# A change to a kernel

A Trainium2 kernel in Tile for eight cores. Each change is traced through the code before it is run; then its result is given, and at the end why.

## The inputs

From the reference program:

~~~python
kernel_name = 'mk_xattn_ffn_d1_seqx_r4_4d04ca'
~~~

The reference program's inputs, by name, type and shape, before any split over the cores:

~~~text
x: bfloat16 [8, 512, 256]
ctx_1024: bfloat16 [8, 512, 256]
L0_xattn_wq_w: bfloat16 [256, 256]
L0_xattn_wq_b: bfloat16 [256]
L0_xattn_wk_w: bfloat16 [256, 256]
L0_xattn_wk_b: bfloat16 [256]
L0_xattn_wv_w: bfloat16 [256, 256]
L0_xattn_wv_b: bfloat16 [256]
L0_xattn_wo_w: bfloat16 [256, 256]
L0_xattn_wo_b: bfloat16 [256]
L0_ffn_router_w: bfloat16 [8, 256]
L0_ffn_w1: bfloat16 [8, 256, 1024]
L0_ffn_w2: bfloat16 [8, 1024, 256]
~~~

## The kernel

This version passes the check below.

~~~python
import concourse.tile as tile
import concourse.bass as bass
from concourse import libnrt, mybir
F32 = mybir.dt.float32
BF = mybir.dt.bfloat16
I32 = mybir.dt.int32
U32 = mybir.dt.uint32
I16 = mybir.dt.int16
AF = mybir.ActivationFunctionType
ALU = mybir.AluOpType
AX = mybir.AxisListType
PA = libnrt.PhysicalAddress
ALL8 = ("core_a", "core_b", "hbm")
def input_shard_spec():
    return {"x": (ALL8, None, None), "ctx_1024": (ALL8, None, None)}
def kernel(tc, ins, outs):
    nc = tc.nc
    out = outs[0]
    x_d = ins["x"]
    c_d = ins["ctx_1024"]
    with (
        tc.sbuf_pool(name="const", bufs=1) as cp,
        tc.sbuf_pool(name="work", bufs=1) as wp,
        tc.psum_pool(name="ps", bufs=1) as ps,
    ):
        E = mybir.EngineType
        x_sb = cp.tile([128, 4, 256], BF, name="x_sb")
        c_sb = cp.tile([128, 4, 256], BF, name="c_sb")
        wsb = {nm: cp.tile([128, 2, 256], BF, name=nm + "_sb") for nm in ("wk", "wq", "wv", "wo")}
        def load_x(eng, dst, src, i):
            eng.dma_start(out=dst[:, 2 * i:2 * i + 2, :],
                          in_=src[0, i * 256:(i + 1) * 256, :].rearrange("(p a) d -> p a d", p=128))
        def load_w(eng, nm):
            eng.dma_start(out=wsb[nm][:], in_=ins[f"L0_xattn_{nm}_w"].rearrange("(a p) d -> p a d", p=128))
        load_x(nc.sync, x_sb, x_d, 0)
        load_x(nc.scalar, c_sb, c_d, 0)
        load_w(nc.sync, "wk")
        load_x(nc.scalar, c_sb, c_d, 1)
        load_w(nc.sync, "wq")
        nc.scalar.preload_act_table_set("natural_log_exp_and_others")
        ones = cp.tile([128, 128], BF, name="ones")
        nc.vector.memset(ones[:], 1.0)
        zeros = cp.tile([128, 512], BF, name="zeros")
        nc.vector.memset(zeros[:], 0.0)
        ident = cp.tile([128, 128], BF, name="ident")
        nc.gpsimd.affine_select(out=ident[:], in_=ones[:], pattern=[[-1, 128]], compare_op=ALU.is_equal,
                                fill=0.0, base=0, channel_multiplier=1)
        brow = cp.tile([1, 2, 256], BF, name="brow")
        bvo = cp.tile([128, 2, 256], BF, name="bvo")
        for i, nm in ((1, "wk"), (0, "wq")):
            nc.gpsimd.dma_start(out=brow[:, i, :], in_=ins[f"L0_xattn_{nm}_b"][None, :])
        load_x(nc.sync, x_sb, x_d, 1)
        load_w(nc.sync, "wv")
        load_w(nc.sync, "wo")
        for i, nm in ((2, "wv"), (3, "wo")):
            nc.sync.dma_start(out=bvo[:, i - 2, :], in_=ins[f"L0_xattn_{nm}_b"][None, :].broadcast_to([128, 256]))
        r_sb = cp.tile([8, 256], BF, name="r_sb")
        nc.sync.dma_start(out=r_sb[:], in_=ins["L0_ffn_router_w"][:, :])
        w1_sb = cp.tile([128, 8, 2, 1024], BF, name="w1_sb")
        w2_sb = cp.tile([128, 8, 8, 256], BF, name="w2_sb")
        def load_experts():
            for e in range(8):
                nc.sync.dma_start(out=w1_sb[:, e], in_=ins["L0_ffn_w1"][e].rearrange("(c p) h -> p c h", p=128))
                nc.sync.dma_start(out=w2_sb[:, e], in_=ins["L0_ffn_w2"][e].rearrange("(m p) d -> p m d", p=128))
        hm0 = cp.tile([128, 8], F32, name="hm0")
        hmask = cp.tile([128, 8], F32, name="hmask")
        nc.gpsimd.affine_select(out=hm0[:], in_=ones[:, 0:8], pattern=[[-16, 8]], compare_op=ALU.is_ge,
                                fill=0.0, base=0, channel_multiplier=1)
        nc.gpsimd.affine_select(out=hmask[:], in_=hm0[:], pattern=[[16, 8]], compare_op=ALU.is_ge,
                                fill=0.0, base=15, channel_multiplier=-1)
        epst = cp.tile([128, 1], F32, name="epst")
        nc.vector.memset(epst[:], 1e-5)
        v_aug = cp.tile([128, 4, 16, 17], BF, name="v_aug")
        nc.gpsimd.memset(v_aug[:, :, :, 16:17], 1.0)
        mone = cp.tile([128, 2], F32, name="mone")
        nc.gpsimd.memset(mone[:], -1.0)
        euler = cp.tile([128, 8], F32, name="euler")
        nc.gpsimd.memset(euler[:], 2.718281828459045)
        gatew = cp.tile([128, 8], F32, name="gatew")
        nc.gpsimd.memset(gatew[:, 0:2], 1.0)
        nc.gpsimd.memset(gatew[:, 2:8], 1e-9)
        mhalf = cp.tile([128, 2], F32, name="mhalf")
        nc.gpsimd.memset(mhalf[:], -0.5)
        triu = cp.tile([128, 128], BF, name="triu")
        nc.gpsimd.affine_select(out=triu[:], in_=ones[:], pattern=[[1, 128]], compare_op=ALU.is_gt,
                                fill=0.0, base=0, channel_multiplier=-1)
        iota0 = cp.tile([128, 512], I16, name="iota0")
        nc.gpsimd.iota(iota0[:], [[1, 512]], base=0, channel_multiplier=0, allow_small_or_imprecise_dtypes=True)
        iota8 = cp.tile([128, 8], F32, name="iota8")
        nc.gpsimd.iota(iota8[:], [[1, 8]], base=0, channel_multiplier=0, allow_small_or_imprecise_dtypes=True)
        ys = [cp.tile([128, 2, 256], BF, name=f"ys{i}") for i in range(4)]
        xsall = [cp.tile([128, 2, 768], BF, name=f"xsall{i}") for i in range(2)]
        for i in range(4):
            nc.gpsimd.memset(ys[i][:], 0.0)
        for i in range(2):
            nc.gpsimd.memset(xsall[i][:, :, 512:768], 0.0)
        def bank(shape, dt, name):
            return ps.tile(shape, dt, name=name, tag="b", bufs=3)
        def big(shape, dt, name):
            return ps.tile(shape, dt, name=name, tag="sc", bufs=2)
        def ln_stats(src):
            st = wp.tile([128, 2, 6], F32, name="st", bufs=2)
            mv = wp.tile([128, 2, 2], F32, name="mv", bufs=2)
            for a in range(2):
                nc.vector.bn_stats(out=st[:, a, :], in_=src[a])
            for a in range(2):
                nc.vector.bn_aggr(out=mv[:, a, :], in_=st[:, a, :])
            return mv
        def ln_rstd(mv, on_act, rs=None):
            if rs is None:
                rs = wp.tile([128, 2], F32, name="rs0", bufs=2)
            if on_act:
                nc.scalar.activation(rs[:], mv[:, :, 1], AF.Ln, bias=epst[:])
                nc.scalar.activation(rs[:], rs[:], AF.Exp, scale=-0.5)
            else:
                nc.vector.tensor_scalar(out=rs[:], in0=mv[:, :, 1], scalar1=1e-5, scalar2=None, op0=ALU.add)
                nc.gpsimd.tensor_tensor(out=rs[:], in0=rs[:], in1=mhalf[:], op=ALU.pow)
            return rs
        def ln_apply(src, mv, rs):
            xn = wp.tile([128, 2, 256], BF, name="xn", bufs=3)
            for a in range(2):
                nc.vector.tensor_scalar(out=xn[:, a, :], in0=src[a], scalar1=mv[:, a, 0:1], scalar2=rs[:, a:a + 1],
                                        op0=ALU.subtract, op1=ALU.mult)
            return xn
        def transpose_pair(src):
            p = bank([128, 2, 256], BF, "tpp")
            transpose_into(p, src)
            return p
        def transpose_into(p, src):
            for a in range(2):
                for c in range(2):
                    nc.tensor.transpose(p[:, c, a * 128:(a + 1) * 128], src[:, a, c * 128:(c + 1) * 128], ident[:])
        wT = {}
        def transpose_weight(nm, on_act=False):
            p = transpose_pair(wsb[nm])
            wT[nm] = cp.tile([128, 2, 256], BF, name=nm + "T")
            if on_act:
                nc.scalar.copy(wT[nm][:], p[:])
            else:
                nc.vector.tensor_copy(wT[nm][:], p[:])
        cT = cp.tile([128, 2, 512], BF, name="cT")
        kT = cp.tile([128, 2, 512], BF, name="kT")
        kz = cp.tile([128, 16, 512], BF, name="kz")
        xnT = cp.tile([128, 2, 512], BF, name="xnT")
        qT = cp.tile([128, 2, 512], BF, name="qT")
        bcol = cp.tile([128, 4], F32, name="bcol")
        rT = cp.tile([128, 2, 8], BF, name="rT")
        res = cp.tile([128, 4, 256], BF, name="res")
        def make_c(i, on_act):
            p = transpose_pair(c_sb[:, 2 * i:2 * i + 2, :])
            if on_act:
                nc.scalar.copy(cT[:, :, i * 256:(i + 1) * 256], p[:])
            else:
                nc.vector.tensor_copy(cT[:, :, i * 256:(i + 1) * 256], p[:])
        def make_bcol():
            bcp = bank([128, 4], F32, "bcp")
            for i in range(2):
                for c in range(2):
                    nc.tensor.matmul(bcp[:, 2 * i + c:2 * i + c + 1], lhsT=brow[0:1, i, c * 128:(c + 1) * 128],
                                     rhs=ones[0:1, 0:1], start=True, stop=True)
            nc.vector.tensor_copy(bcol[:], bcp[:])
        def make_k(G, on_act):
            kp = bank([128, 512], F32, "kp")
            for c in range(2):
                nc.tensor.matmul(kp[:], lhsT=wT["wk"][:, c, G * 128:(G + 1) * 128], rhs=cT[:, c, :],
                                 start=c == 0, stop=c == 1)
            if on_act:
                nc.scalar.activation(kT[:, G, :], kp[:], AF.Identity, bias=bcol[:, 2 + G:3 + G])
            else:
                nc.vector.tensor_scalar(out=kT[:, G, :], in0=kp[:], scalar1=bcol[:, 2 + G:3 + G], scalar2=None,
                                        op0=ALU.add)
        def make_kz(h):
            nc.vector.tensor_scalar(out=kz[:, h, :], in0=kT[:, h // 8, :], scalar1=hmask[:, h % 8:h % 8 + 1],
                                    scalar2=None, op0=ALU.mult)
        def q_proj(hf, Gs, on_act=False):
            for G in Gs:
                qp = bank([128, 256], F32, "qp")
                for c in range(2):
                    nc.tensor.matmul(qp[:], lhsT=wT["wq"][:, c, G * 128:(G + 1) * 128],
                                     rhs=xnT[:, c, hf * 256:(hf + 1) * 256], start=c == 0, stop=c == 1)
                if on_act:
                    nc.scalar.activation(qT[:, G, hf * 256:(hf + 1) * 256], qp[:], AF.Identity, bias=bcol[:, G:G + 1])
                else:
                    nc.vector.tensor_scalar(out=qT[:, G, hf * 256:(hf + 1) * 256], in0=qp[:],
                                            scalar1=bcol[:, G:G + 1], scalar2=None, op0=ALU.add)
        def x_src(hf):
            return [x_sb[:, 2 * hf + a, :] for a in range(2)]
        def xn_transposed(hf, xn):
            p = transpose_pair(xn)
            nc.vector.tensor_copy(xnT[:, :, hf * 256:(hf + 1) * 256], p[:])
        def make_v(a2):
            vp = bank([128, 2, 256], F32, "vp")
            for a in range(2):
                s0 = (2 * a2 + a) * 128
                for c in range(2):
                    nc.tensor.matmul(vp[:, a, :], lhsT=cT[:, c, s0:s0 + 128], rhs=wT["wv"][:, c, :],
                                     start=c == 0, stop=c == 1)
            for a in range(2):
                nc.vector.tensor_tensor(out=v_aug[:, 2 * a2 + a, :, 0:16],
                                        in0=vp[:, a, :].rearrange("p (h d) -> p h d", h=16),
                                        in1=bvo[:, 0, :].rearrange("p (h d) -> p h d", h=16), op=ALU.add)
        def make_rT():
            rTp = bank([128, 2, 8], BF, "rTp")
            for c in range(2):
                nc.tensor.transpose(rTp[:, c, :], r_sb[:, c * 128:(c + 1) * 128], ident[0:8, 0:8])
            nc.vector.tensor_copy(rT[:], rTp[:])
        scs, pts, avs, ats, rds = {}, {}, {}, {}, {}
        def qk(u):
            hf, h = divmod(u, 16)
            sc = big([128, 4, 256], F32, "sc")
            for st in range(4):
                nc.tensor.matmul(sc[:, st, :], lhsT=kz[:, h, st * 128:(st + 1) * 128],
                                 rhs=qT[:, h // 8, hf * 256:(hf + 1) * 256], start=True, stop=True)
            scs[u] = sc
        def ex(u):
            pt = wp.tile([128, 4, 256], BF, name="pt", bufs=5)
            nc.scalar.activation(pt[:], scs.pop(u)[:], AF.Exp, scale=0.25)
            pts[u] = pt
        def av(u):
            hf, h = divmod(u, 16)
            G, j = divmod(h, 8)
            if j == 0:
                avs[hf, G] = ps.tile([128, 2, 8, 17], F32, name="av", bufs=1)
                if G == 0:
                    ats[hf] = wp.tile([128, 2, 256], BF, name="at", bufs=2)
                    rds[hf] = wp.tile([128, 2, 2, 8, 1], F32, name="rd", bufs=2)
            o = avs[hf, G]
            pt = pts.pop(u)
            for a in range(2):
                for st in range(4):
                    nc.tensor.matmul(o[:, a, j, :], lhsT=pt[:, st, a * 128:(a + 1) * 128],
                                     rhs=v_aug[:, st, h, :], start=st == 0, stop=st == 3)
            if j == 7:
                rd = rds[hf][:, G]
                nc.vector.reciprocal(rd, o[:, :, :, 16:17])
                nc.vector.tensor_tensor(
                    out=ats[hf][:, :, G * 128:(G + 1) * 128].rearrange("p a (h d) -> p a h d", h=8),
                    in0=o[:, :, :, 0:16], in1=rd.broadcast_to([128, 2, 8, 16]), op=ALU.mult)
        bad = {}
        def check_rows(hf, r):
            rd = rds[hf][:].rearrange("p g a h o -> p (g a h o)")
            cl = wp.tile([128, 32], F32, name="cl", bufs=2)
            ok = wp.tile([128, 32], BF, name="ok", bufs=2)
            nc.vector.tensor_scalar(out=cl[:], in0=rd, scalar1=1e-30, scalar2=1e25, op0=ALU.max, op1=ALU.min)
            nc.vector.tensor_tensor(out=ok[:], in0=cl[:], in1=rd, op=ALU.is_equal)
            yield
            cnt = bank([128, 32], F32, "cnt")
            nc.tensor.matmul(cnt[:], lhsT=ones[:], rhs=ok[:], start=True, stop=True)
            tot = wp.tile([1, 1], F32, name="tot", bufs=2)
            nc.vector.reduce_sum(out=tot[:], in_=cnt[0:1, :], axis=AX.X)
            toti = wp.tile([1, 1], I32, name="toti", bufs=2)
            nc.vector.tensor_scalar(out=toti[:], in0=tot[:], scalar1=-1.0, scalar2=4096.0, op0=ALU.mult, op1=ALU.add)
            yield
            bad[hf] = nc.values_load(toti[0:1, 0:1], min_val=0, max_val=4096,
                                     skip_runtime_bounds_check_because="a count of 4096 zeros and ones")
            yield
            with tc.If(bad[hf] != 0, label=f"guard{hf}"):
                one = ps.tile([128, 512], F32, name="av", bufs=1) if hf else bank([128, 512], F32, "one")
                safe_attention(hf, one)
                redo = project(hf, r, one)
                if hf:
                    step(redo)
                else:
                    drain(redo)
            yield
        def safe_attention(hf, sc):
            tp = sc[:].bitcast(BF)[:, 0:512].rearrange("p (s t) -> p s t", s=4)
            with tc.For_i(0, 8) as j:
                for G in range(2):
                    for a in range(2):
                        nc.tensor.matmul(sc[:], lhsT=qT[:, G, hf * 256 + a * 128:hf * 256 + (a + 1) * 128],
                                         rhs=kz[:, bass.ds(j + 8 * G, 1), :].rearrange("p o s -> p (o s)"),
                                         start=True, stop=True)
                        mx = wp.tile([128, 1], F32, name="gmx")
                        nc.vector.reduce_max(out=mx[:], in_=sc[:], axis=AX.X)
                        sh = wp.tile([128, 512], F32, name="gsh")
                        nc.vector.tensor_scalar(out=sh[:], in0=sc[:], scalar1=mx[:], scalar2=0.25,
                                                op0=ALU.subtract, op1=ALU.mult)
                        prt = wp.tile([128, 2, 512], BF, name="gpr")
                        pr = prt[:, 0, :]
                        nc.gpsimd.tensor_tensor(out=pr, in0=euler[:, 0:1].broadcast_to([128, 512]), in1=sh[:],
                                                op=ALU.pow)
                        for st in range(4):
                            nc.tensor.transpose(tp[:, st, :], pr[:, st * 128:(st + 1) * 128], ident[:])
                        pt = prt[:, 1, :].rearrange("p (s t) -> p s t", s=4)
                        nc.vector.tensor_copy(pt, tp)
                        for st in range(4):
                            nc.tensor.matmul(sc[:, 0:17], lhsT=pt[:, st, :],
                                             rhs=v_aug[:, st, bass.ds(j + 8 * G, 1), :].rearrange("p o d -> p (o d)"),
                                             start=st == 0, stop=st == 3)
                        rd = wp.tile([128, 1], F32, name="grd")
                        nc.vector.reciprocal(rd[:], sc[:, 16:17])
                        nc.vector.tensor_scalar(out=ats[hf][:, a, bass.ds(j * 16 + G * 128, 16)], in0=sc[:, 0:16],
                                                scalar1=rd[:], scalar2=None, op0=ALU.mult)
        def project(hf, r, one=None):
            if "x2" not in r:
                r.update(aT=wp.tile([128, 2, 256], BF, name="aT", bufs=2),
                         x2=wp.tile([128, 2, 256], F32, name="x2", bufs=2),
                         st=wp.tile([128, 2, 6], F32, name="st", bufs=2),
                         mv=wp.tile([128, 2, 2], F32, name="mv", bufs=2),
                         rs=wp.tile([128, 2], F32, name="rs", bufs=2))
            aT, x2, st, mv, rs = (r[k] for k in ("aT", "x2", "st", "mv", "rs"))
            for a in range(2 if one is None or hf == 0 else 0):
                nc.gpsimd.tensor_tensor(out=x2[:, a, :], in0=x_sb[:, 2 * hf + a, :], in1=bvo[:, 1, :], op=ALU.add)
            if one is None:
                p = transpose_pair(ats[hf])
                nc.vector.tensor_copy(aT[:], p[:])
            else:
                p = one[:].bitcast(BF)[:, 0:512].rearrange("p (c t) -> p c t", c=2)
                transpose_into(p, ats[hf])
                nc.vector.tensor_copy(aT[:], p)
            yield
            if one is None:
                op = [bank([128, 256], F32, "op")[:] for _ in range(2)]
            else:
                op = [one[:, a * 256:(a + 1) * 256] for a in range(2)]
            for a in range(2):
                for G in range(2):
                    nc.tensor.matmul(op[a], lhsT=aT[:, G, a * 128:(a + 1) * 128], rhs=wT["wo"][:, G, :],
                                     start=G == 0, stop=G == 1)
                nc.vector.tensor_tensor(out=x2[:, a, :], in0=op[a], in1=x2[:, a, :], op=ALU.add)
                nc.vector.bn_stats(out=st[:, a, :], in_=x2[:, a, :])
                if a:
                    for b in range(2):
                        nc.vector.bn_aggr(out=mv[:, b, :], in_=st[:, b, :])
                    ln_rstd(mv, False, rs)
                yield
        def chain(hf, r):
            yield from project(hf, r)
            mv, rs = r["mv"], r["rs"]
            src = [r["x2"][:, a, :] for a in range(2)]
            xn = ln_apply(src, mv, rs)
            yield
            p2 = transpose_pair(xn)
            xT = wp.tile([128, 2, 256], BF, name="xT", bufs=2)
            nc.vector.tensor_copy(xT[:], p2[:])
            yield
            lp = bank([128, 2, 8], F32, "lp")
            for a in range(2):
                for c in range(2):
                    nc.tensor.matmul(lp[:, a, :], lhsT=xT[:, c, a * 128:(a + 1) * 128], rhs=rT[:, c, :],
                                     start=c == 0, stop=c == 1)
            top = wp.tile([128, 2, 8], F32, name="top", bufs=2)
            idx = wp.tile([128, 2, 8, 1], U32, name="idx", bufs=2)
            for a in range(2):
                nc.vector.max(out=top[:, a, :], in_=lp[:, a, :])
            for a in range(2):
                nc.vector.max_index(out=idx[:, a, :, 0], in_max=top[:, a, :], in_values=lp[:, a, :])
            cmp = wp.tile([128, 2, 2, 2, 8], F32, name="cmp", bufs=2)
            for q, o in ((0, ALU.is_equal), (1, ALU.is_gt)):
                nc.vector.tensor_tensor(out=cmp[:, q], in0=iota8[:, None, None, :].broadcast_to([128, 2, 2, 8]),
                                        in1=idx[:, :, 0:2, :].broadcast_to([128, 2, 2, 8]), op=o)
            mk = wp.tile([128, 2, 2, 8], BF, name="mk", bufs=2)
            cv = cmp[:].rearrange("p q a k e -> p (q a) k e")
            nc.vector.tensor_tensor(out=mk[:].rearrange("p q a e -> p (q a) e"), in0=cv[:, :, 0, :], in1=cv[:, :, 1, :],
                                    op=ALU.add)
            dl = wp.tile([128, 2, 8], F32, name="dl", bufs=2)
            nc.vector.tensor_tensor(out=dl[:], in0=top[:], in1=top[:, :, 0:1].broadcast_to([128, 2, 8]), op=ALU.subtract)
            yield
            pp = bank([128, 4, 1, 8], F32, "pp")
            for i, terms in enumerate((
                ((triu, 0, 0), (ones, 1, 0), (ones, 1, 1)),
                ((ones, 0, 0), (triu, 0, 1), (ones, 1, 0), (ones, 1, 1)),
                ((ones, 0, 0), (ones, 0, 1)),
                ((ones, 1, 0), (ones, 1, 1)),
            )):
                for j, (w, q, a) in enumerate(terms):
                    nc.tensor.matmul(pp[:, i, 0, :], lhsT=w[:], rhs=mk[:, q, a, :], start=j == 0,
                                     stop=j == len(terms) - 1)
            gk = wp.tile([128, 2, 2, 8], F32, name="gk", bufs=2)
            nc.vector.tensor_tensor(out=gk[:], in0=cmp[:, 0], in1=pp[:, 0:2].broadcast_to([128, 2, 2, 8]), op=ALU.mult)
            ni = wp.tile([1, 8], I32, name="ni", bufs=2)
            nc.vector.tensor_scalar(out=ni[:], in0=pp[0:1, 2, 0, :], scalar1=1.0, scalar2=256.0, op0=ALU.max, op1=ALU.min)
            gp = wp.tile([128, 4], F32, name="gp", bufs=2)
            nc.vector.reduce_sum(out=gp[:], in_=gk[:].rearrange("p a k e -> p (a k) e"), axis=AX.X)
            ofi = wp.tile([1, 8], I32, name="ofi", bufs=2)
            nc.vector.tensor_scalar(out=ofi[:], in0=pp[0:1, 3, 0, :], scalar1=512.0, scalar2=None, op0=ALU.min)
            r.update(ni=ni, ofi=ofi, gp=gp, dl=dl)
            d0 = wp.tile([128, 2, 512], BF, name="d0", bufs=2)
            dis = wp.tile([128, 2, 512], BF, name="dis", bufs=2)
            r.update(d0=d0, dis=dis)
            for a in range(2):
                nc.vector.tensor_scalar(out=d0[:, a, :], in0=iota0[:], scalar1=gp[:, 2 * a:2 * a + 1], scalar2=None,
                                        op0=ALU.is_equal)
                nc.vector.tensor_scalar(out=dis[:, a, :], in0=iota0[:], scalar1=gp[:, 2 * a + 1:2 * a + 2],
                                        scalar2=None, op0=ALU.is_equal)
                nc.vector.tensor_tensor(out=dis[:, a, :], in0=dis[:, a, :], in1=d0[:, a, :], op=ALU.add)
                yield
            for c in range(2):
                xg = bank([128, 512], F32, "xg")
                for a in range(2):
                    nc.tensor.matmul(xg[:], lhsT=xn[:, a, c * 128:(c + 1) * 128], rhs=dis[:, a, :],
                                     start=a == 0, stop=a == 1)
                if c and hf:
                    nc.scalar.copy(xsall[hf][:, c, 0:512], xg[:])
                else:
                    nc.vector.tensor_copy(xsall[hf][:, c, 0:512], xg[:])
                yield
        def combine_matrix(hf, r):
            P = nc.gpsimd
            dl = r["dl"]
            if hf == 0:
                es = r["es"]
            else:
                es = wp.tile([128, 2, 8], F32, name="es", bufs=2)
                th = wp.tile([128, 2, 8], F32, name="th")
                td = wp.tile([128, 2, 8], F32, name="td")
                nc.scalar.activation(th[:], dl[:], AF.Tanh, scale=0.5)
                nc.vector.tensor_scalar(out=td[:], in0=th[:], scalar1=-1.0, scalar2=1.0, op0=ALU.mult, op1=ALU.add)
                nc.vector.reciprocal(td[:], td[:])
                nc.vector.scalar_tensor_tensor(out=es[:], in0=th[:], scalar=1.0, in1=td[:], op0=ALU.add, op1=ALU.mult)
            ew = wp.tile([128, 2, 8], F32, name="ew", bufs=2)
            P.tensor_tensor(out=ew[:], in0=es[:], in1=gatew[:, None, :].broadcast_to([128, 2, 8]), op=ALU.mult)
            h = 4
            while h:
                P.tensor_tensor(out=ew[:, :, 0:h], in0=ew[:, :, 0:h], in1=ew[:, :, h:2 * h], op=ALU.add)
                h //= 2
            zi = wp.tile([128, 2, 1], F32, name="zi", bufs=2)
            P.tensor_tensor(out=zi[:], in0=ew[:, :, 0:1], in1=mone[:].unsqueeze(2), op=ALU.pow)
            cw = wp.tile([128, 2, 2], F32, name="cw", bufs=2)
            P.tensor_tensor(out=cw[:], in0=es[:, :, 0:2], in1=zi[:].broadcast_to([128, 2, 2]), op=ALU.mult)
            cb = wp.tile([128, 2, 2], BF, name="cb", bufs=2)
            P.tensor_tensor(out=cb[:, :, 0], in0=cw[:, :, 0], in1=cw[:, :, 1], op=ALU.subtract)
            P.tensor_copy(cb[:, :, 1], cw[:, :, 1])
            yield
            gt = ps.tile([128, 4], F32, name="gt", tag="av", bufs=1)
            for b in range(4):
                for a in range(2):
                    for k, oh in enumerate(("d0", "dis")):
                        nc.tensor.matmul(gt[:, b:b + 1], lhsT=r[oh][:, a, b * 128:(b + 1) * 128], rhs=cb[:, a, k:k + 1],
                                         start=a + k == 0, stop=a + k == 2)
            gs = wp.tile([128, 4], F32, name="gs", bufs=2)
            nc.vector.tensor_copy(gs[:], gt[:])
            yield
            S = wp.tile([128, 4, 256], BF, name="S", bufs=2)
            r["S"] = S
            for b2 in range(2):
                sp = bank([128, 2, 256], BF, "sp")
                for b in range(2):
                    for a in range(2):
                        nc.tensor.transpose(sp[:, b, a * 128:(a + 1) * 128],
                                            r["dis"][:, a, (2 * b2 + b) * 128:(2 * b2 + b + 1) * 128], ident[:])
                for b in range(2):
                    g = gs[:, 2 * b2 + b:2 * b2 + b + 1]
                    if b2:
                        nc.scalar.activation(S[:, 2 * b2 + b, :], sp[:, b, :], AF.Identity, scale=g)
                    else:
                        nc.vector.tensor_scalar(out=S[:, b, :], in0=sp[:, b, :], scalar1=g, scalar2=None, op0=ALU.mult)
                yield
        def loads(eng, ap, lo, hi):
            _, vals = nc.values_load_multi_w_load_instructions(
                ap, engines=[eng.engine], min_val=lo, max_val=hi,
                skip_runtime_bounds_check_because="counts are clamped and offsets are partial sums of 512 one-hots")
            return vals
        shapes = {}
        def prep(hf, r, eng):
            n = loads(eng, r["ni"][0:1, 0:8], 1, 256)
            p = {nc.tensor: [], nc.scalar: [(256, 4)], nc.vector: [(256, 2)]}[eng]
            regs = [eng.shape_register(hf * 8 + e) for e in range(8)]
            for q in range(2):
                eng.move_shape(regs[4 * q:4 * q + 4], [[(1, n[e])] + p for e in range(4 * q, 4 * q + 4)])
            shapes[hf, eng] = regs
            if eng is nc.scalar and hf == 0:
                regs = [eng.shape_register(16 + e) for e in range(8)]
                for q in range(2):
                    eng.move_shape(regs[4 * q:4 * q + 4], [[(1, n[e]), (256, 2)] for e in range(4 * q, 4 * q + 4)])
                shapes["y"] = regs
        offs = {}
        def prep_off(hf, r, eng):
            offs[hf, eng] = loads(eng, r["ofi"][0:1, 0:8], 0, 512)
        fs = {}
        def f_x(hf, e):
            xs = wp.tile([128, 2, 256], BF, name="xs", bufs=4)
            nc.vector.tensor_copy(xs[:], xsall[hf][:, :, bass.ds(offs[hf, nc.vector][e], 256)])
            fs["x", hf, e] = xs
        def f_w1(hf, e, q):
            P, A = shapes[hf, nc.tensor][e], shapes[hf, nc.scalar][e]
            xs = fs["x", hf, e]
            if q == 0:
                fs["h", hf, e] = wp.tile([128, 8, 256], BF, name="hT", bufs=3)
            hT = fs["h", hf, e]
            hp = big([128, 4, 256], F32, "hp")
            for m in range(4):
                for c in range(2):
                    k = (4 * q + m) * 128
                    nc.tensor.matmul(hp[:, m, :].shape_from_register(P), lhsT=w1_sb[:, e, c, k:k + 128],
                                     rhs=xs[:, c, :].shape_from_register(P), start=c == 0, stop=c == 1)
            nc.scalar.activation(hT[:, 4 * q:4 * q + 4, :].shape_from_register(A), hp[:].shape_from_register(A), AF.Gelu)
        def f_w2(hf, e, ycat, copier):
            P = shapes[hf, nc.tensor][e]
            hT = fs["h", hf, e]
            yp = bank([128, 2, 256], F32, "yp")
            for c in range(2):
                for m in range(8):
                    nc.tensor.matmul(yp[:, c, :].shape_from_register(P), lhsT=w2_sb[:, e, m, c * 128:(c + 1) * 128],
                                     rhs=hT[:, m, :].shape_from_register(P), start=m == 0, stop=m == 7)
            ysb = ys[e % 4]
            if hf == 0:
                V = shapes["y"][e]
                nc.scalar.activation(ysb[:].shape_from_register(V), yp[:].shape_from_register(V), AF.Identity)
            else:
                V = shapes[hf, nc.vector][e]
                nc.vector.tensor_copy(ysb[:].shape_from_register(V), yp[:].shape_from_register(V))
            copier.tensor_copy(ycat[:, :, bass.ds(offs[hf, copier][e], 256)], ysb[:])
        def f_end(hf, r, ycat):
            y = wp.tile([128, 4, 256], BF, name="y", bufs=2)
            for b2 in range(2):
                tp = bank([128, 2, 256], BF, "tp")
                for b in range(2):
                    for c in range(2):
                        bb = 2 * b2 + b
                        nc.tensor.transpose(tp[:, b, c * 128:(c + 1) * 128], ycat[:, c, bb * 128:(bb + 1) * 128], ident[:])
                if b2:
                    nc.scalar.copy(y[:, 2 * b2:2 * b2 + 2, :], tp[:])
                else:
                    nc.vector.tensor_copy(y[:, 0:2, :], tp[:])
            yield
            fo = [bank([128, 256], F32, "fo") for _ in range(2)]
            for b2 in range(2):
                for a in range(2):
                    for b in range(2 * b2, 2 * b2 + 2):
                        nc.tensor.matmul(fo[a][:], lhsT=r["S"][:, b, a * 128:(a + 1) * 128], rhs=y[:, b, :],
                                         start=b == 0, stop=b == 3)
            for a in range(2):
                nc.vector.tensor_tensor(out=res[:, 2 * hf + a, :], in0=fo[a][:], in1=r["x2"][:, a, :], op=ALU.add)
                yield
        def step(g):
            if g is not None:
                next(g, None)
        def drain(g):
            for _ in g:
                pass
        every = cp.tile([128, 8, 4, 256], BF, name="every")
        rank = nc.sync.partition_id()
        rank2 = nc.partition_id()
        exch = {}
        def send(hf):
            if "cc" not in exch:
                exch["ctx"] = tc.collective(replica_groups=[list(range(8))], shared_outs=[every[:]], sems=8)
                exch["cc"] = exch["ctx"].__enter__()
            cc = exch["cc"]
            cols = slice(2 * hf, 2 * hf + 2)
            for arm in tc.SwitchCoreId([E.Pool]):
                phys = int(arm) % 128
                chip = phys - phys % 8
                log = {p: libnrt.physical_to_logical_core_id(p, arm.node_id_4) for p in range(chip, chip + 8)}
                me = log[phys] % 8
                root = [p for p in log if log[p] == log[phys] - me][0]
                if me == 0:
                    n = {log[p] % 8: libnrt.get_dma_mask_from_physical(p, root).bit_count() for p in log if p != root}
                    if hf == 0:
                        cc.wait_entry_barrier(synchronizes=[])
                        cc.wait_inc(cc.sems[0], sum(n.values()), acquire=[every[:, 1:8, cols, :]])
                    else:
                        for r in range(1, 8):
                            cc.wait_inc(cc.sems[r], n[r], acquire=[every[:, r, cols, :]])
                else:
                    pa = PA.from_phys(root, node_id=arm.node_id_4)
                    cc.remote_dma(every[:, me, cols, :], res[:, cols, :], remote_sem=cc.sems[me if hf else 0],
                                  pid=pa.pnc, routing_id=pa.rid,
                                  dma_engine_mask=libnrt.get_dma_mask_from_physical(phys, root))
            def store(eng, r):
                src = every[:, r, cols, :] if r else res[:, cols, :]
                eng.dma_start(out=out[r, hf * 256:(hf + 1) * 256].rearrange("(p a) d -> p a d", p=128), in_=src)
            if hf == 0:
                with tc.If(rank == 0):
                    for r in range(8):
                        store(nc.sync, r)
            else:
                with tc.If(rank2 == 0):
                    for r in range(8):
                        store((nc.scalar, nc.sync, nc.gpsimd)[r % 3], r)
        def finish_exchange():
            exch["ctx"].__exit__(None, None, None)
        with tc.manual_schedule(engines={E.PE, E.Activation, E.DVE}):
            warm = bank([128, 512], F32, "warm")
            for _ in range(5):
                nc.tensor.matmul(warm[:], lhsT=ones[:], rhs=zeros[:], start=True, stop=True)
            mv = ln_stats(x_src(0))
            make_c(0, False)
            transpose_weight("wk")
            rs = ln_rstd(mv, True)
            xn = ln_apply(x_src(0), mv, rs)
            make_c(1, True)
            make_bcol()
            transpose_weight("wq", True)
            xn_transposed(0, xn)
            make_k(0, True)
            q_proj(0, [0], True)
            make_kz(0)
            make_kz(1)
            make_kz(2)
            qk(0)
            transpose_weight("wv")
            make_kz(3)
            qk(1)
            make_v(0)
            load_experts()
            r0, r1 = {}, {}
            c0 = chain(0, r0)
            g0, g1 = check_rows(0, r0), check_rows(1, r1)
            sc0, sm0 = (lambda: step(c0)), (lambda: step(m0))
            sg0, sg1 = (lambda: step(g0)), (lambda: step(g1))
            def gate0():
                r0["es"] = wp.tile([128, 2, 8], F32, name="es", bufs=2)
                nc.scalar.activation(r0["es"][:], r0["dl"][:], AF.Exp)
            m0 = combine_matrix(0, r0)
            ln = {}
            def ln_a():
                ln["mv"] = ln_stats(x_src(1))
                ln["rs"] = ln_rstd(ln["mv"], False)
            def ln_b():
                ln["xn"] = ln_apply(x_src(1), ln["mv"], ln["rs"])
            todo = {
                1: [lambda: make_v(1)],
                2: [lambda: make_k(1, False)],
                4: [lambda: q_proj(0, [1])],
                6: [ln_a],
                8: [ln_b],
                9: [lambda: xn_transposed(1, ln["xn"])],
                10: [lambda: q_proj(1, [0])],
                11: [lambda: q_proj(1, [1])],
                12: [lambda: transpose_weight("wo")],
                13: [make_rT],
                15: [sg0],
                16: [sc0],
                16.5: [sg0],
                17: [sc0],
                18: [sc0],
                20: [sg0],
                21: [sg0, sc0],
                22: [sc0],
                23: [sc0],
                25: [sc0, sc0, lambda: prep_off(0, r0, nc.gpsimd)],
                27: [lambda: prep_off(0, r0, nc.vector), lambda: gate0()],
                28: [sm0],
                29.5: [sc0],
                30.5: [lambda: prep(0, r0, nc.tensor)],
                31.5: [sc0, lambda: f_x(0, 0)],
                31: [lambda: prep(0, r0, nc.scalar)],
            }
            pend = []
            for u in range(32):
                if u + 2 < 32:
                    qk(u + 2)
                ex(u)
                for f in todo.get(u + 0.5, []):
                    f()
                pend.append(u)
                if u >= 3:
                    for _ in range(2):
                        if pend:
                            av(pend.pop(0))
                if u + 4 < 16:
                    make_kz(u + 4)
                for f in todo.get(u, []):
                    f()
            while pend:
                av(pend.pop(0))
            sg1()
            f_x(0, 1)
            ycat = [wp.tile([128, 2, 768], BF, name="ycat", bufs=2) for _ in range(2)]
            def experts(hf, side, copier):
                def at(*key):
                    for f in side.get(key, []):
                        f()
                f_w1(hf, 0, 0)
                f_w1(hf, 0, 1)
                if hf:
                    f_x(hf, 4)
                at("w1", 0)
                for e in range(8):
                    if e + 1 < 8:
                        f_w1(hf, e + 1, 0)
                        at("mid", e + 1)
                        f_w1(hf, e + 1, 1)
                        at("w1", e + 1)
                    f_w2(hf, e, ycat[hf], copier(e))
                    at("w2", e)
                    if 0 < e < 4:
                        f_x(hf, e + 4)
            c1 = chain(1, r1)
            m1 = combine_matrix(1, r1)
            e0 = f_end(0, r0, ycat[0])
            s1, sm0, sm1 = (lambda: step(c1)), (lambda: step(m0)), (lambda: step(m1))
            experts(0, {
                ("w1", 0): [sg1, s1],
                ("w1", 1): [sg1, sg1, lambda: f_x(0, 2), lambda: f_x(0, 3), s1, s1],
                ("w1", 2): [lambda: f_x(0, 4), sm0, sm0],
                ("w2", 1): [s1],
                ("mid", 3): [s1],
                ("w2", 2): [s1, sm0],
                ("w2", 3): [s1, s1],
                ("w2", 5): [s1, s1, lambda: prep_off(1, r1, nc.vector), lambda: prep(1, r1, nc.scalar)],
                ("w1", 7): [lambda: f_x(1, 0), lambda: prep(1, r1, nc.tensor)],
                ("w2", 6): [lambda: f_x(1, 1), lambda: f_x(1, 2), lambda: prep(1, r1, nc.vector)],
                ("w2", 7): [lambda: f_x(1, 3), sm1],
            }, lambda e: nc.gpsimd)
            drain(c1)
            prep_off(1, r1, nc.gpsimd)
            se0 = lambda: step(e0)
            experts(1, {
                ("w2", 1): [se0],
                ("w2", 2): [se0, se0, se0, lambda: send(0)],
                ("w2", 3): [sm1],
                ("w2", 4): [sm1],
                ("w2", 5): [sm1, lambda: drain(m1)],
            }, lambda e: nc.vector if e > 5 else nc.gpsimd)
            drain(f_end(1, r1, ycat[1]))
            send(1)
            finish_exchange()
~~~

## The check

Each version is built for the chip and then run in the instruction-level simulator with its race detector on. The run must end, and the outputs must be finite and agree with the reference within bounds. A version can fail by a data race, a semaphore race, a deadlock, NaN or inf, wrong values, a read of memory that it has not written, or a refusal by the build. The simulator fills memory that was never written with NaN and refuses most reads of bytes that still belong to an earlier tile. Tile gives a tile its slot at its first write; tiles of one tag take their slots in the order in which the code first writes them, while other ready work may be reordered; a deadlock over slots is found when the kernel is built. The race detector takes semaphore waits and drains, with what follows from them, as order. Queue order serves between TensorE's matmuls and transposes, except in the row-tile case below; on another engine it does not order a compute instruction's write after an earlier compute instruction's read, whatever the distance. It also counts as data races, when nothing orders them, two engines on one PSUM bank and 32-partition quadrant, reads included; two matmuls from different row tiles of one tiling mode into one bank and quadrant; and two Pool instructions in which different Q7 cores both read or both write the same 16 partitions, the cores being counted from each operand's start partition. A wait on an engine's compute instruction covers its earlier compute instructions. Most reads of SBUF or PSUM bytes last written under another tensor's name are refused, padding included.

## Change 1, to the kernel above

~~~diff
--- before.py
+++ after.py
@@ -489,6 +489,19 @@
         def f_w2(hf, e, ycat, copier):
             P = shapes[hf, nc.tensor][e]
             hT = fs["h", hf, e]
+            if hf and e == 7:
+                for c, eng in ((0, nc.vector), (1, nc.scalar)):
+                    yp = bank([128, 256], F32, "yp")
+                    nc.tensor.matmul(yp[:], lhsT=zeros[:, 0:128], rhs=zeros[:, 0:256], start=True, stop=False)
+                    for m in range(8):
+                        nc.tensor.matmul(yp[:].shape_from_register(P), lhsT=w2_sb[:, e, m, c * 128:(c + 1) * 128],
+                                         rhs=hT[:, m, :].shape_from_register(P), start=False, stop=m == 7)
+                    dst = ycat[:, c, bass.ds(offs[hf, eng][e], 256)]
+                    if c:
+                        nc.scalar.copy(dst, yp[:])
+                    else:
+                        nc.vector.tensor_copy(dst, yp[:])
+                return
             yp = bank([128, 2, 256], F32, "yp")
             for c in range(2):
                 for m in range(8):
@@ -504,16 +517,16 @@
             copier.tensor_copy(ycat[:, :, bass.ds(offs[hf, copier][e], 256)], ysb[:])
         def f_end(hf, r, ycat):
             y = wp.tile([128, 4, 256], BF, name="y", bufs=2)
+            tps = []
             for b2 in range(2):
                 tp = bank([128, 2, 256], BF, "tp")
-                for b in range(2):
-                    for c in range(2):
-                        bb = 2 * b2 + b
-                        nc.tensor.transpose(tp[:, b, c * 128:(c + 1) * 128], ycat[:, c, bb * 128:(bb + 1) * 128], ident[:])
-                if b2:
-                    nc.scalar.copy(y[:, 2 * b2:2 * b2 + 2, :], tp[:])
-                else:
-                    nc.vector.tensor_copy(y[:, 0:2, :], tp[:])
+                tps.append(tp)
+            for c in range(2):
+                for bb in range(4):
+                    nc.tensor.transpose(tps[bb // 2][:, bb % 2, c * 128:(c + 1) * 128],
+                                        ycat[:, c, bb * 128:(bb + 1) * 128], ident[:])
+            nc.vector.tensor_copy(y[:, 0:2, :], tps[0][:])
+            nc.scalar.copy(y[:, 2:4, :], tps[1][:])
             yield
             fo = [bank([128, 256], F32, "fo") for _ in range(2)]
             for b2 in range(2):
@@ -700,7 +713,7 @@
             prep_off(1, r1, nc.gpsimd)
             se0 = lambda: step(e0)
             experts(1, {
-                ("w2", 1): [se0],
+                ("w2", 1): [se0, lambda: prep_off(1, r1, nc.scalar)],
                 ("w2", 2): [se0, se0, se0, lambda: send(0)],
                 ("w2", 3): [sm1],
                 ("w2", 4): [sm1],
~~~

### Trace

1. Hunks in order.
 - `f_w2`: for `hf and e == 7` only, two one-bank `yp` tiles of [128, 256] F32 (tag "b", bufs=3), each opened by a zero matmul from `zeros`. They are copied by `nc.vector` (c=0) and `nc.scalar` (c=1) straight to `ycat[:, c, ds(off, 256)]`; `ys[3]` is skipped.
 - `f_end`: both `tp` tiles are held at once, transposes run c-outer, and the two copies come after all eight.
 - `experts(1, …)`: `("w2", 1)` gains `prep_off(1, r1, nc.scalar)`, which reads `ofi` into Activation registers.

2. Accumulation in the new `yp`. The zero matmul has `start=True, stop=False` over 256 columns and 128 partitions. It clears the bits of the bank, writes 0 and sets the bits of columns 0 to 255. The eight following matmuls have `start=False` and write n columns. The Trainium skill's page on PSUM says such a matmul adds where the bit is set, so columns 0..n-1 hold 0 plus the eight products and columns n..255 hold 0. Does anything clear the bits midway? The two c tiles are separate tiles with separate banks, and PE runs c=0's nine matmuls and then c=1's nine. Nothing intervenes in either bank. On the hardware `last_mm` behaves as 0x0, and a synchronised mid-group read is allowed, so columns n..255 are readable there.

3. Operands of those matmuls. `zeros[:, 0:128]` and `zeros[:, 0:256]` lie inside [128, 512] BF, are filled by `nc.vector.memset(zeros[:], 0.0)`, and belong to a `cp` tile of its own name, so no later tile takes its bytes. The output is 1024 bytes, inside one bank. `hT[:, m, :].shape_from_register(P)` covers n columns, all written by the Gelu under A, which carries the same n[e]. Columns of `hT` beyond n, which may be old, are not read. Closed by the common `r["ni"]`.

4. Is all of `yp` written before `nc.scalar.copy(dst, yp[:])` reads it whole? The old code read only n columns per half. Here the zero matmul writes all 256 under the same tile, so no NaN and no foreign bytes are met.

5. Values in `ycat[1]`. In the old path the tail beyond n came from `ysb`, which held older rows; here it is 0. Expert 7 is last, so its tail begins at off7 + n7. The counts over 256 tokens with two picks sum to 512, so for n7 ≥ 1, off7 + n7 = 512. Example: off7 = 450 and n7 = 62 writes 450 to 705, real data to 511 and zeros from 512. For n7 = 0 the clamp gives n = 1 and off7 = 512, so columns 512 to 767 are written. The transposes read only `bb * 128` to 511. The largest end is 512 + 256 = 768, the tile's width. Values agree and bounds hold.

6. Offsets. `offs[1, nc.vector]` is set in experts(0) at `("w2", 5)`. `offs[1, nc.scalar]` is set in experts(1) after `f_w2(1, 1)`, six experts before its use at e=7. Does `at` reach it? `at("w2", 1)` runs both lambdas in the list. `ofi` for hf=1 is written by DVE in chain c1, and only two such tiles exist with bufs=2, so no later tile takes its slot. The loader runs with `engines=[eng.engine]`, the same call as `prep(…, nc.scalar)` on `ni`, so the values belong to the Activation engine that uses them. The register budget is not printed. What Activation adds is a load of eight offsets, of which only the one for expert 7 is used; its `n` values are consumed by `move_shape` at once, and DVE loads two sets of eight offsets, one after the other.

7. Order of writes into `ycat[1]`. Experts 0 to 5 write through Pool, expert 6 through DVE over both c, expert 7 through DVE (c=0) and ACT (c=1). Columns off7.. overlap expert 6's tail, so does ACT's write follow DVE's? The two are on different engines and overlap on c=1. Tile tracks writes after writes on a tile and adds the semaphore. With register offsets the tracked extent must cover the possible range; expert 6's DVE write after expert 5's Pool write relies on the same extent. DVE's and ACT's expert-7 writes lie in rows c=0 and c=1, bytes 0 to 1535 and 1536 to 3071, and are disjoint. The transposes of each c read after their writer through Tile's read-after-write edges.

8. Engine legality. ACT reads PSUM and writes SBUF BF at a 2-byte element start; DVE does the same. The skill allows any element-aligned start in SBUF. The Copy function sits in every table set, so the load of Gelu's set does not spoil it.

9. PSUM banks at e=7. Tag "b" goes yp6, yp7a, yp7b, then tps[0], tps[1] over three slots. yp6 is released by DVE's shaped copy, yp7a by DVE's copy and yp7b by ACT's. DVE reads yp7a while PE writes yp7b: different banks. tps[0] takes yp6's slot and tps[1] yp7a's, each after the reader. No copy waits on a later PE instruction, so there is no cycle.

10. The same for `f_end(0)`, inside experts(1) after `f_w2(1, 1)`. The slots are yp0, yp1, then tps[0], tps[1]. DVE's copy of tps[0] now waits for PE's c=1 transposes, which come after the first write of tps[1] in PE order. tps[1] needs the slot of an earlier tile, whose evacuation sits earlier in DVE's queue than the tps copies. yp0 and yp1 are evacuated by `nc.vector.tensor_copy(ysb…)` before. Two held tiles fit in three slots. The next `fo` pair comes after yp2, when both tps copies are already issued.

11. Transposes. c=0 runs bb=0..3 into `tps[bb // 2][:, bb % 2, 0:128]`, and c=1 fills 128:256. For bb=3, c=1: tps[1], half 1, columns 128 to 255, as before. Each transpose overwrites aligned even runs, and clearing bits does no harm because none accumulates. DVE's read of bank 0 waits for c=1, bb=1; ACT's read of bank 1 waits for c=1, bb=3. PE writes the other bank meanwhile, so there is no collision. `y[:, 0:2]` and `y[:, 2:4]` are disjoint.

12. Cross-core parts. `res`, `send` and the semaphores are untouched. The ACT offset for expert 7 lives across `send(0)`, whose branches hold Pool and sync work only; Pool's offsets already live across its own branch.

13. Weighing. No step led to a fault. The riskiest new access is ACT's register-offset write of `ycat[:, 1, …]` over expert 6's DVE tail, closed by Tile's write-after-write tracking and by the offsets loaded at `("w2", 1)`. The remaining doubts are an unseen register budget or a builder check on the partly shaped accumulation group. The forecast is a pass.

Verdict before the run: it passes the check (chance of passing: 84 in 100).

### Result

The version passed the check.

## Why change 1 passed

A near version read memory that it had not written, or went out of bounds:

~~~text
concourse.bass_interp.WorkerFailure: Worker process crashed during simulation: 6 (exit code 1)
Worker 6 raised RuntimeError: Attempt to read data for psum tensor yp_2885 (id: 134) accessed memory that's potentially conflicting with
- sp_2828 (line 98, id: 129)
~~~

From that version to this one:

~~~diff
--- before.py
+++ after.py
@@ -493,7 +493,8 @@
                 for c, eng in ((0, nc.vector), (1, nc.scalar)):
                     yp = bank([128, 256], F32, "yp")
+                    nc.tensor.matmul(yp[:], lhsT=zeros[:, 0:128], rhs=zeros[:, 0:256], start=True, stop=False)
                     for m in range(8):
                         nc.tensor.matmul(yp[:].shape_from_register(P), lhsT=w2_sb[:, e, m, c * 128:(c + 1) * 128],
-                                         rhs=hT[:, m, :].shape_from_register(P), start=m == 0, stop=m == 7)
+                                         rhs=hT[:, m, :].shape_from_register(P), start=False, stop=m == 7)
                     dst = ycat[:, c, bass.ds(offs[hf, eng][e], 256)]
                     if c:
~~~

The easiest place to break is the full-width read of a tile that the expert matmuls fill only in part. Those matmuls write `yp[:].shape_from_register(P)`, which is n columns. `nc.vector.tensor_copy(dst, yp[:])` and `nc.scalar.copy(dst, yp[:])` read all 256. The opening matmul on `zeros[:, 0:128]` and `zeros[:, 0:256]` with `start=True` writes all 256 columns under the new tile and sets their bits. The eight matmuls with `start=False` then add to zero in columns 0 to n-1, and the rest stay zero.

The near version lacks that matmul and starts with `start=m == 0`. Columns from n on then keep an earlier tile's bytes, and the simulator refuses the read: `yp_2885` conflicts with `sp_2828`. `sp` shares tag "b" and its three slots with `yp`. Likely `yp_2885` is one of the two expert-7 tiles; the message does not say which. The rule is the check's: it refuses most reads of bytes still belonging to an earlier tile. The accumulate-where-set rule comes from the Trainium skill's PSUM page.

In the kernel before the change, the shaped copy `yp[:].shape_from_register(V)` read only the n written columns, and `ysb`, zeroed once, supplied the tail.

On a chip. No chip run of this version is shown, and a pass in the simulator leaves that open.

The trace in hindsight. The forecast was right. Step 4 decided it: the zero matmul writes all 256 columns under the same tile before the whole-tile copy. Step 2 supplied the other half, that the later `start=False` matmuls add to those zeros. Step 13 named the offset write into `ycat` as the riskiest access, while the near version's message shows the refusal at a read of `yp`. The pass settles, for the simulator and the build, the doubts left in step 13: the unprinted register budget and a builder check on the partly shaped accumulation group. Steps 7 and 9 rested on Tile's tracking of register-offset extents and its slot assignment, which are not printed; the pass agrees with both.

To carry over. When a copy out of PSUM is widened to the full tile while the matmuls still write a register-sized part, check that something has written every column under that tile before the copy.
